# A change to a kernel

A Trainium2 kernel in raw Bass. Each change is traced through the code before it is run; then its result is given, and at the end why.

## The kernel

This version passes the check below. Parts that the changes do not touch are left out, as marked.

~~~python
from contextlib import ExitStack
import concourse.bass as bass
from concourse import mybir
from concourse.alu_op_type import AluOpType as ALU
ACT = mybir.ActivationFunctionType
F32 = mybir.dt.float32
F16 = mybir.dt.float16
BF16 = mybir.dt.bfloat16
I32 = mybir.dt.int32
U8 = mybir.dt.uint8
AX_X = mybir.AxisListType.X
ABSMAX = bass.bass_isa.ReduceOp.absmax
P = 128
# ... lines 14 to 18 left out
def at(start, size=1):
    return bass.ds(start, size)
# ... lines 21 to 23 left out
def wait_if(eng, semaphore, value):
    if not isinstance(value, int) or value > 0:
        eng.wait_ge(semaphore, value)
def run_first(eng, body):
    body(0, 0)
    body(1, 1)
    with eng.Fori(1, 4) as j:
        for u in range(2):
            body(2 * j + u, u)
    for i in range(8, 11):
        body(i, i % 2)
def run_second(eng, body):
    with eng.Fori(0, 5) as j:
        for u in range(2):
            body(2 * j + u, u)
    body(10, 0)
def flamingo_gated_block(nc, x, ctx_in, g_xattn, g_ffn, gate_q, gate_s, gate_z, gate_i,
                         up_q, up_s, up_z, up_i, down_q, down_s, down_z, down_i, out):
    B, S, D = x.shape
    INTER = gate_q.shape[1]
    GI, GD = gate_s.shape[0], down_s.shape[0]
    KT = D // P
    NT = -(-INTER // P)
    NPAD = NT * P
    HALF = B * S // 2
    BH = HALF // S
    LASTK = INTER - (NT - 1) * P
    TABLE = 2 * NPAD + D
    SCALE = float(S) ** -0.5
    assert S == P and D == 512 and HALF == 512 and KT == 4 and NT == 11 and GD <= 32
    with ExitStack() as stack:
        def sb(name, shape, dt):
            return stack.enter_context(nc.sbuf_tensor(name, shape, dt))
        def sem(name):
            return stack.enter_context(nc.semaphore(name))
        EARLY = B * D + 4 * 2 * D
        shared = sb("shared", [P, EARLY + TABLE], F32)
        ctx_sb = shared[:, 0:B * D].rearrange("p (b d) -> p b d", b=B)
        early = [shared[:, (B + 2 * n) * D:(B + 2 * n + 2) * D].rearrange("p (u d) -> p u d", u=2) for n in range(4)]
        query, ctxT, queryT, normed = early
        scale_rows = shared[:, EARLY:EARLY + TABLE]
        hidden = shared[:, 0:NT * B * S].bitcast(F16).rearrange("p (a i m) -> p a i m", a=2, i=NT)
        h_hi, h_lo = hidden[:, 0], hidden[:, 1]
        x_sb = sb("x_sb", [P, B, D], F32)
        nT_hi = sb("nT_hi", [P, KT, B * S], F16)
        nT_lo = sb("nT_lo", [P, KT, B * S], F16)
        qw = sb("qw", [P, 2, NPAD], I32)
        qd = sb("qd", [P, NT, D], I32)
# ... lines 72 to 87 stand in the diff
        h_f32 = work[:, 8 * D:10 * D].rearrange("p (u n) -> p u n", u=2)
        probs = sb("probs", [P, 2, P], F32)
# ... lines 90 to 96 stand in the diff
        top = sb("top", [P, 8], F32)
        top2 = sb("top2", [P, 16], F32)
        exp2 = top2[:, 0:3]
        inv2 = top2[:, 3:6]
        c_w = top2[:, 6:9]
        kappa = top2[:, 9:10]
        silu_scale = top2[:, 10:11]
        tau_a = top2[:, 11:12]
        tau = top2[:, 12:13]
        stats = sb("stats", [P, 2, B, 6], F32)
# ... lines 107 to 112 stand in the diff
        queryT_ps = [psum[:, 2], psum[:, 3]]
        score_ps = psum[:, 4, 0:P]
        value_ps = psum[:, 5]
        nT_ps = [psum[:, 6], psum[:, 7]]
        s_ps, z_ps = psum[:, 0:2], psum[:, 2:4]
        gate_ps = [psum[:, 4], psum[:, 5]]
        up_ps = [psum[:, 6], psum[:, 7]]
# ... lines 120 to 136 stand in the diff
        gathered, diff_made, w_formed, w_hi_made, w_lo_made = (sem(n) for n in ("gathered", "diff_made", "w_formed", "w_hi_made", "w_lo_made"))
        acc_ready, silu_made, h_formed, h_hi_made, h_lo_made = (sem(n) for n in ("acc_ready", "silu_made", "h_formed", "h_hi_made", "h_lo_made"))
        down_ready, out_formed, stored = sem("down_ready"), sem("out_formed"), sem("stored")
# ... lines 140 to 164 stand in the diff
            sp.wait_ge(stored, 16 * B)
        @block.gpsimd
# ... lines 167 to 172 stand in the diff
                               pattern=[[-1, P]], channel_multiplier=1).then_inc(ident_made, 1)
# ... lines 174 to 207 stand in the diff
                                   w_hi[:, at(i), :, :].rearrange("p a t n -> p (a t n)"), ALU.subtract).then_inc(w_lo_made, 1)
            def low_w_down(i, u):
                pool.wait_ge(w_hi_made, NT + i + 1)
                pool.tensor_tensor(flat(wd[:, at(i), 1]), w_f32[:, u, 0:D], flat(wd[:, at(i), 0]), ALU.subtract).then_inc(w_lo_made, 1)
            def low_h(half, i, u):
                n = half * NT + i
                pool.wait_ge(h_hi_made, n + 1)
                pool.tensor_tensor(flat(h_lo[:, at(i), half * HALF:(half + 1) * HALF]), h_f32[:, u, :],
                                   flat(h_hi[:, at(i), half * HALF:(half + 1) * HALF]), ALU.subtract).then_inc(h_lo_made, 1)
            def first_half(i, u):
                if not isinstance(i, int) or i + 2 < NT:
                    low_w_gate_up(i + 2, u)
                low_h(0, i, u)
            def second_half(i, u):
                low_w_down(i, u ^ 1)
                low_h(1, i, u ^ 1)
            low_w_gate_up(0, 0)
            low_w_gate_up(1, 1)
            run_first(pool, first_half)
            run_second(pool, second_half)
        @block.vector
        def _(dve):
            def ln_stats(ln, b):
                n = mv_count[ln, b]
                if ln == 0:
                    dve.wait_ge(x_in[b], 16)
                else:
                    dve.wait_ge(x2_made, b + 1)
# ... lines 236 to 247 stand in the diff
                dve.wait_ge(max_made, b + 1)
                dve.tensor_scalar(smax[:, 1, b:b + 1], smax[:, 0, b:b + 1], SCALE, None, ALU.mult).then_inc(bias_made, 1)
            def normalise(b):
                dve.wait_ge(exp_made, b + 1)
                dve.reciprocal(smax[:, 3, b:b + 1], smax[:, 2, b:b + 1]).then_inc(inv_made, 1)
                dve.wait_ge(inv_made, b + 1)
                dve.tensor_scalar(probs[:, b % 2, :], probs[:, b % 2, :], smax[:, 3, b:b + 1], None, ALU.mult).then_inc(probs_made, 1)
            def residual(b):
                dve.wait_ge(valued, b + 1)
                if b == 0:
                    dve.wait_ge(tanh_made, 1)
# ... lines 259 to 287 stand in the diff
                for n, (lo, hi) in enumerate(((0, a), (a, bb), (bb, bb + GD * D // P))):
                    dve.tensor_reduce(top[:, n:n + 1], scale_flat[:, lo:hi], AX_X, ALU.max,
                                      apply_absolute_value=True).then_inc(own_top, 1)
            def scalars():
                dve.wait_ge(all_top, 1)
                dve.tensor_scalar(top[:, 3:6], top[:, 3:6], FLOOR, None, ALU.max).then_inc(scalar_step, 1)
                dve.wait_ge(scalar_step, 1)
                dve.tensor_scalar(exp2.bitcast(I32), top[:, 3:6].bitcast(I32), 0x7F800000, None, ALU.bitwise_and).then_inc(scalar_step, 1)
                dve.wait_ge(scalar_step, 2)
                dve.reciprocal(inv2, exp2).then_inc(scalar_step, 1)
                dve.wait_ge(scalar_step, 3)
                dve.tensor_scalar(c_w, inv2, 2.0 ** WBITS, None, ALU.mult).then_inc(scalars_made, 1)
                dve.tensor_scalar(kappa, inv2[:, 0:1], 2.0 ** KBITS, None, ALU.mult).then_inc(scalars_made, 1)
                dve.tensor_scalar(silu_scale, exp2[:, 0:1], 2.0 ** -(XBITS + WBITS), None, ALU.mult).then_inc(scalars_made, 1)
                dve.scalar_tensor_tensor(out=tau_a, in0=exp2[:, 0:1], scalar=2.0 ** -(XBITS + 2 * WBITS + KBITS), in1=exp2[:, 1:2],
                                         op0=ALU.mult, op1=ALU.mult).then_inc(scalar_step, 1)
                dve.wait_ge(scalar_step, 4)
                dve.wait_ge(tanh_made, 1)
                dve.scalar_tensor_tensor(out=tau, in0=tau_a, scalar=exp2[:, 2:3], in1=tanhs[:, 1:2],
                                         op0=ALU.mult, op1=ALU.mult).then_inc(scalars_made, 1)
            def unpack_gate_up():
                dve.wait_ge(qw_in, 64)
                dve.wait_ge(rows_cleared, 3)
                dve.tensor_scalar(qw[0:64, :, :], qw[0:64, :, :], 0x0F0F0F0F, None, ALU.bitwise_and).then_inc(qw_unpacked, 1)
                dve.tensor_scalar(qw[64:P, :, :], qw[64:P, :, :], 4, 0x0F0F0F0F, ALU.logical_shift_right, ALU.bitwise_and).then_inc(qw_unpacked, 1)
            def zeros():
                dve.wait_ge(zeros_in, 48)
                zb = zq[:, :].bitcast(U8)
# ... lines 316 to 375 stand in the diff
                for tb in range(2):
                    nib = qw[:, tb, :].bitcast(U8)
                    dve.tensor_tensor(diff[:, tb * D:(tb + 1) * D].rearrange("p (t n) -> p t n", t=KT),
                                      nib.rearrange("p (n t) -> p t n", t=KT)[:, :, at(i * P, P)], z_ps[:, tb, :].rearrange("p (t n) -> p t n", t=KT),
                                      ALU.subtract).then_inc(diff_made, 1)
                for tb in range(2):
                    dve.wait_ge(diff_made, 2 * i + tb + 1)
                    wait_if(dve, w_lo_made, i - 1)
                    dve.scalar_tensor_tensor(out=w_f32[:, u, tb * D:(tb + 1) * D], in0=diff[:, tb * D:(tb + 1) * D], scalar=c_w[:, tb:tb + 1],
                                             in1=s_ps[:, tb, :], op0=ALU.mult, op1=ALU.mult).then_inc(w_formed, 1)
            def dequant_down(i, u):
                dve.wait_ge(gathered, NT + i + 1)
                dve.wait_ge(w_formed, 2 * NT + i)
                dve.tensor_tensor(diff[:, 0:D], flat(qd[:, at(i), :]), zd_ps, ALU.subtract).then_inc(diff_made, 1)
                dve.wait_ge(diff_made, 2 * NT + i + 1)
                dve.wait_ge(w_lo_made, NT + i - 1)
                dve.scalar_tensor_tensor(out=w_f32[:, u, 0:D], in0=diff[:, 0:D], scalar=c_w[:, 2:3], in1=sd_ps,
                                         op0=ALU.mult, op1=ALU.mult).then_inc(w_formed, 1)
            def form_hidden(n, u):
                dve.wait_ge(silu_made, n + 1)
                wait_if(dve, h_lo_made, n - 1)
                dve.scalar_tensor_tensor(out=h_f32[:, u, :], in0=silu[:, u, :], scalar=kappa, in1=up_ps[u],
                                         op0=ALU.mult, op1=ALU.mult).then_inc(h_formed, 1)
# ... lines 399 to 411 stand in the diff
            dve.wait_ge(qd_in, 16 * NT)
            dve.tensor_scalar(qd[:, :, :], qd[:, :, :], lane[:, 2:3], lane[:, 3:4], ALU.logical_shift_right, ALU.bitwise_and).then_inc(qd_unpacked, 1)
            dve.wait_ge(qd_unpacked, 1)
            run_second(dve, second_half)
            with dve.Fori(0, B) as m:
                dve.wait_ge(down_ready, m + 1)
                row = flat(x_sb[:, at(m), :])
                dve.scalar_tensor_tensor(out=row, in0=flat(psum[:, at(m), :]), scalar=tau, in1=row,
# ... lines 420 to 450 stand in the diff
                    act.wait_ge(valued, b - 1)
                act.activation(probs[:, b % 2, :], score_ps, ACT.Exp, bias=smax[:, 1, b:b + 1], scale=SCALE,
                               accum_out=smax[:, 2, b:b + 1]).then_inc(exp_made, 1)
            def n_high(b):
# ... lines 455 to 468 stand in the diff
            def high_w_down(i, u):
                act.wait_ge(w_formed, 2 * NT + i + 1)
                act.activation(flat(wd[:, at(i), 0]), w_f32[:, u, 0:D], ACT.Copy).then_inc(w_hi_made, 1)
            def gate_silu(n, u):
                act.wait_ge(acc_ready, n + 1)
                wait_if(act, h_formed, n - 1)
                act.activation(silu[:, u, :], gate_ps[u], ACT.Silu, scale=silu_scale).then_inc(silu_made, 1)
            def high_h(half, i, u):
                act.wait_ge(h_formed, half * NT + i + 1)
                act.activation(flat(h_hi[:, at(i), half * HALF:(half + 1) * HALF]), h_f32[:, u, :], ACT.Copy).then_inc(h_hi_made, 1)
            def first_half(i, u):
                if not isinstance(i, int) or i + 2 < NT:
                    high_w_gate_up(i + 2, u)
                gate_silu(i, u)
                high_h(0, i, u)
            def second_half(i, u):
                high_w_down(i, u ^ 1)
                gate_silu(NT + i, u ^ 1)
                high_h(1, i, u ^ 1)
            high_w_gate_up(0, 0)
            high_w_gate_up(1, 1)
            act.wait_ge(scalars_made, 4)
            run_first(act, first_half)
            run_second(act, second_half)
        @block.tensor
        def _(pe):
            def turn(b):
                pe.wait_ge(ctx_loaded[b], 16)
                if b >= 2:
                    pe.wait_ge(turned_copied, 2 * (b - 1))
                for t in range(KT):
                    pe.transpose(ctxT_ps[b % 2][:, t * P:(t + 1) * P], ctx_sb[:, b, t * P:(t + 1) * P], ident[:, :])
                pe.wait_ge(query_made, b + 1)
                for t in range(KT):
                    mm = pe.transpose(queryT_ps[b % 2][:, t * P:(t + 1) * P], query[:, b % 2, t * P:(t + 1) * P], ident[:, :])
                mm.then_inc(turned, 1)
            def scores(b):
                pe.wait_ge(turned_copied, 2 * (b + 1))
                if b:
                    pe.wait_ge(exp_made, b)
                for t in range(KT):
                    mm = pe.matmul(score_ps, queryT[:, b % 2, t * P:(t + 1) * P], ctxT[:, b % 2, t * P:(t + 1) * P],
                                   start=(t == 0), stop=(t == KT - 1))
                mm.then_inc(scored, 1)
            def values(b):
                pe.wait_ge(probs_made, b + 1)
                if b:
                    pe.wait_ge(x2_made, b)
                pe.matmul(value_ps, probs[:, b % 2, :], ctx_sb[:, b, :], start=True, stop=True).then_inc(valued, 1)
            def turn_normed(b):
                pe.wait_ge(normed_made, b + 1)
                if b >= 2:
                    pe.wait_ge(n_lo_made, b - 1)
                for t in range(KT):
                    mm = pe.transpose(nT_ps[b % 2][:, t * P:(t + 1) * P], normed[:, b % 2, t * P:(t + 1) * P], ident[:, :])
                mm.then_inc(n_turned, 1)
# ... lines 525 to 553 stand in the diff
                    pe.wait_ge(w_lo_made, i + 1)
                wait_if(pe, h_formed, n - 1)
                tok = slice(half * HALF, (half + 1) * HALF)
                for tb, acc in enumerate((gate_ps[u], up_ps[u])):
                    for t in range(KT):
                        hi = flat(w_hi[:, at(i), tb, t * P:(t + 1) * P])
                        lo = flat(w_lo[:, at(i), tb, t * P:(t + 1) * P])
                        pe.matmul(acc, hi, nT_hi[:, t, tok], start=(t == 0), stop=False)
                        pe.matmul(acc, hi, nT_lo[:, t, tok], start=False, stop=False)
                        mm = pe.matmul(acc, lo, nT_hi[:, t, tok], start=False, stop=(t == KT - 1))
                mm.then_inc(acc_ready, 1)
            def first_half(i, u):
                if not isinstance(i, int) or i + 2 < NT:
# ... lines 567 to 575 stand in the diff
            gather_gate_up(1)
            pe.wait_ge(n_lo_made, B)
            run_first(pe, first_half)
            run_second(pe, second_half)
            pe.wait_ge(w_lo_made, 2 * NT)
            for half in range(2):
                pe.wait_ge(h_lo_made, (half + 1) * NT)
                with pe.Fori(half * BH, (half + 1) * BH) as m:
                    acc = flat(psum[:, at(m), :])
                    for i in range(NT):
                        hi = flat(h_hi[:, i:i + 1, at(m * P, P)])
                        lo = flat(h_lo[:, i:i + 1, at(m * P, P)])
                        pe.matmul(acc, hi, wd[:, i, 0], start=(i == 0), stop=False)
                        pe.matmul(acc, hi, wd[:, i, 1], start=False, stop=False)
                        mm = pe.matmul(acc, lo, wd[:, i, 0], start=False, stop=(i == NT - 1))
                    mm.then_inc(down_ready, 1)
_INS = ["x", "ctx_4096", "g_xattn", "g_ffn"] + [f"L0_ffn_{m}_{part}" for m in ("gate", "up", "down")
                                                 for part in ("qweight", "scales", "qzeros", "g_idx")]
_OUTS = [((8, 128, 512), "float32")]
def kernel(**inputs):
    import numpy as _np
    import concourse.bacc as _bacc
    from concourse import mybir as _mybir
    from concourse.bass_utils import run_bass_kernel_spmd as _run
    nc = _bacc.Bacc("TRN2", target_bir_lowering=False, num_devices=1)
    arrays, args = {}, []
    for name in _INS:
        a = _np.ascontiguousarray(inputs[name])
        arrays[f"in_{name}_dram"] = a
        args.append(nc.dram_tensor(f"in_{name}_dram", a.shape, _mybir.dt.from_np(a.dtype), kind="ExternalInput").ap())
    for n, (shape, dtype) in enumerate(_OUTS):
        dt = _mybir.dt.from_np(_np.dtype(dtype))
        args.append(nc.dram_tensor(f"out_{n}_dram", shape, dt, kind="ExternalOutput").ap())
    flamingo_gated_block(nc, *args)
    r = _run(nc, [arrays], core_ids=[0])
    return r.results[0]["out_0_dram"]
~~~

## The check

Each version is built for the chip and then run in the instruction-level simulator with its race detector on. The run must end, and the outputs must be finite and agree with the reference within bounds. A version can fail by a data race, a semaphore race, a deadlock, NaN or inf, wrong values, a read of memory that it has not written, or a refusal by the build. The simulator fills memory that was never written with NaN and refuses most reads of bytes that still belong to an earlier tile.

## Change 1, to the kernel above

~~~diff
--- before.py
+++ after.py
@@ -72,16 +72,15 @@
         wd = qd[:, :, :].bitcast(F16).rearrange("p i (a n) -> p i a n", a=2)
         w_hi = sb("w_hi", [P, NT, 2, KT * P], F16)
         w_lo = sb("w_lo", [P, NT, 2, KT * P], F16)
-        table = sb("table", [P, TABLE], BF16)
+        table_s = sb("table_s", [P, TABLE], BF16)
+        table_z = sb("table_z", [32, TABLE], BF16)
         ZW = (2 * INTER + D) // 8
         zq = sb("zq", [P, ZW], I32)
         z8 = sb("z8", [P, TABLE], U8)
-        oh_s = sb("oh_s", [P, 2 * D + NPAD], BF16)
-        oh_z = sb("oh_z", [P, 2 * D + NPAD], BF16)
+        onehot = sb("onehot", [P, 2 * D + NPAD], BF16)
         work = sb("work", [P, 10 * D], F32)
-        IDX = 2 * D + INTER
-        idx_i = work[:, 0:IDX].bitcast(I32)
-        idx_f = work[:, 5 * D:5 * D + IDX]
+        idx_i = [work[:, 0:2 * D].bitcast(I32), scale_rows[:, 0:INTER].bitcast(I32)]
+        idx_f = [work[:, 2 * D:4 * D], scale_rows[:, INTER:2 * INTER]]
         w_f32 = work[:, 0:4 * D].rearrange("p (u n) -> p u n", u=2)
         diff = work[:, 4 * D:6 * D]
         silu = work[:, 6 * D:8 * D].rearrange("p (u n) -> p u n", u=2)
@@ -90,7 +89,7 @@
         ident = sb("ident", [P, P], F32)
         scale_flat = sb("scale_flat", [P, 2 * GI * INTER // P + GD * D // P], F32)
         lane = sb("lane", [P, 4], I32)
-        pick = sb("pick", [P, 2], F32)
+        pick = sb("pick", [P, 1], F32)
         half_pow = sb("half_pow", [P, 1], F32)
         gates = sb("gates", [P, 2], F32)
         tanhs = sb("tanhs", [P, 2], F32)
@@ -107,6 +106,7 @@
         mv = sb("mv", [P, 2, B, 2], F32)
         veps = sb("veps", [P, 2, B], F32)
         rstd = sb("rstd", [P, 2, B], F32)
+        shift = sb("shift", [P, 2, B], F32)
         smax = sb("smax", [P, 4, B], F32)
         psum = stack.enter_context(nc.psum_tensor("psum", [P, 8, 512], F32))
         ctxT_ps = [psum[:, 0], psum[:, 1]]
@@ -120,17 +120,18 @@
         sd_ps, zd_ps = psum[:, 0], psum[:, 2]
         x_in = [sem(f"x_in{b}") for b in range(B)]
         ctx_loaded = [sem(f"ctx_loaded{b}") for b in range(B)]
-        gates_in, flat_in, rows_in, zeros_in, idx_in = (sem(n) for n in ("gates_in", "flat_in", "rows_in", "zeros_in", "idx_in"))
+        gates_in, flat_in, rows_in, zeros_in, idx_in, idx_down_in = (sem(n) for n in ("gates_in", "flat_in", "rows_in", "zeros_in", "idx_in", "idx_down_in"))
         qw_in, qd_in = sem("qw_in"), sem("qd_in")
         const_made, ident_made, rows_cleared = sem("const_made"), sem("ident_made"), sem("rows_cleared")
         lane_made = sem("lane_made")
-        stats_made, mv_made, veps_made, rstd_made = sem("stats_made"), sem("mv_made"), sem("veps_made"), sem("rstd_made")
+        stats_made, mv_made, veps_made, rstd_made, shift_made = (sem(n) for n in ("stats_made", "mv_made", "veps_made", "rstd_made", "shift_made"))
         normed_made, query_made = sem("normed_made"), sem("query_made")
         turned, turned_copied = sem("turned"), sem("turned_copied")
         scored, max_made, bias_made, exp_made = sem("scored"), sem("max_made"), sem("bias_made"), sem("exp_made")
         inv_made, probs_made, valued, x2_made = sem("inv_made"), sem("probs_made"), sem("valued"), sem("x2_made")
         n_turned, n_hi_made, n_lo_made = sem("n_turned"), sem("n_hi_made"), sem("n_lo_made")
-        split_step, zeros_step, zeros_made = sem("split_step"), sem("zeros_step"), sem("zeros_made")
+        part1_made, rest1_made, part2_made, part3_made = (sem(n) for n in ("part1_made", "rest1_made", "part2_made", "part3_made"))
+        zeros_step, zeros_made = sem("zeros_step"), sem("zeros_made")
         idx_step, onehot_made = sem("idx_step"), sem("onehot_made")
         qw_unpacked, qd_unpacked = sem("qw_unpacked"), sem("qd_unpacked")
         own_top, all_top, scalar_step, scalars_made, tanh_made = (sem(n) for n in ("own_top", "all_top", "scalar_step", "scalars_made", "tanh_made"))
@@ -140,25 +141,40 @@
         block = stack.enter_context(nc.Block())
         def column(vec, lo, n):
             return bass.AP(tensor=vec.tensor, offset=vec.offset + lo, ap=[[0, P], [1, n]])
-        ln_order = [(0, 0), (0, 1)]
-        for s in range(B + 2):
-            ln_order += [(0, s + 2)] * (s + 2 < B) + [(1, s - 1)] * (0 <= s - 1 < B)
+        CHUNKS = [(n, min(n + 6 * P, TABLE)) for n in range(0, TABLE, 6 * P)]
+        SPLIT_AT = 3
+        ln_order = [(0, 0), (0, 1), (0, 2)]
+        for s in range(B + 1):
+            ln_order += [(0, s + 3)] * (s + 3 < B) + [(1, s - 1)] * (s >= 1)
         mv_count = {key: n + 1 for n, key in enumerate(ln_order)}
         @block.sync
         def _(sp):
+            a = GI * INTER // P
+            small = [(gates[:, 0:1], column(g_xattn, 0, 1), gates_in), (gates[:, 1:2], column(g_ffn, 0, 1), gates_in)]
+            small += [(scale_flat[:, lo:hi], src.rearrange("g n -> (g n)").rearrange("(p c) -> p c", p=P), flat_in)
+                      for lo, hi, src in ((0, a, gate_s), (a, 2 * a, up_s), (2 * a, 2 * a + GD * D // P, down_s))]
+            for r in (0, 64, 96):
+                small += [(scale_rows[r:r + GI, 0:INTER], gate_s, rows_in), (scale_rows[r:r + GI, NPAD:NPAD + INTER], up_s, rows_in),
+                          (scale_rows[r:r + GD, 2 * NPAD:TABLE], down_s, rows_in)]
+            small += [(qw[64 * h:64 * h + 64, tb, 0:INTER], src, qw_in)
+                      for h in range(2) for tb, src in enumerate((gate_q, up_q))]
+            small += [(zq[0:GI, 0:INTER // 8], gate_z, zeros_in), (zq[0:GI, INTER // 8:2 * INTER // 8], up_z, zeros_in),
+                      (zq[0:GD, 2 * INTER // 8:ZW], down_z, zeros_in)]
+            small += [(idx_i[0][:, 0:D], column(gate_i, 0, D), idx_in), (idx_i[0][:, D:2 * D], column(up_i, 0, D), idx_in)]
             for b in range(B):
                 sp.dma_start(x_sb[:, b, :], x[b]).then_inc(x_in[b], 16)
                 sp.dma_start(ctx_sb[:, b, :], ctx_in[b]).then_inc(ctx_loaded[b], 16)
                 if b == 1:
-                    for h in range(2):
-                        sp.dma_start(qw[64 * h:64 * h + 64, 0, 0:INTER], gate_q).then_inc(qw_in, 16)
-                        sp.dma_start(qw[64 * h:64 * h + 64, 1, 0:INTER], up_q).then_inc(qw_in, 16)
+                    sp.wait_ge(rows_cleared, 3)
+                for dst, src, landed in small[5 * (b - 1):5 * b] if 1 <= b < B - 1 else []:
+                    sp.dma_start(dst, src).then_inc(landed, 16)
+            assert len(small) <= 5 * (B - 2)
             for i in range(NT):
                 rows = min(P, INTER - i * P) // 8
                 src = bass.AP(tensor=down_q.tensor, offset=down_q.offset + 16 * i * D, ap=[[D, rows], [0, 8], [1, D]])
-                if i == NT - 1:
-                    sp.wait_ge(rows_cleared, 2)
                 sp.dma_start(qd[0:8 * rows, i, :], src).then_inc(qd_in, 16)
+            sp.wait_ge(part3_made, len(CHUNKS))
+            sp.dma_start(idx_i[1], column(down_i, 0, INTER)).then_inc(idx_down_in, 16)
             with sp.Fori(0, B) as m:
                 sp.wait_ge(out_formed, m + 1)
                 sp.dma_start(out[bass.ds(m, 1)].rearrange("a s d -> (a s) d"), x_sb[:, bass.ds(m, 1), :].rearrange("p a d -> p (a d)")).then_inc(stored, 16)
@@ -167,6 +183,7 @@
         def _(pool):
             pool.memset(scale_rows, 0.0).then_inc(rows_cleared, 1)
             pool.memset(qd[:, NT - 1, :], 0).then_inc(rows_cleared, 1)
+            pool.memset(table_z[:, :].bitcast(I32), 0).then_inc(const_made, 1)
             pool.memset(ident[:, :], 0.0).then_inc(ident_made, 1)
             pool.wait_ge(ident_made, 1)
             pool.affine_select(out=ident[:, :], in_=ident[:, :], compare_op=ALU.not_equal, fill=1.0, base=0,
@@ -174,34 +191,38 @@
             pool.memset(qw[:, :, INTER:NPAD], 0).then_inc(rows_cleared, 1)
             pool.iota(lane[:, 0:1], pattern=[[0, 1]], base=0, channel_multiplier=1).then_inc(const_made, 1)
             pool.memset(half_pow[:, :], -0.5).then_inc(const_made, 1)
-            def tables():
-                n = 0
-                for lo, hi in ((0, NPAD), (NPAD, 2 * NPAD), (2 * NPAD, TABLE)):
-                    yield lambda lo=lo, hi=hi: pool.tensor_copy(table[:, lo:hi], scale_rows[:, lo:hi])
-                    yield lambda lo=lo, hi=hi: pool.tensor_tensor(scale_rows[64:P, lo:hi], scale_rows[64:P, lo:hi], table[64:P, lo:hi], ALU.subtract)
-                    yield lambda lo=lo, hi=hi: pool.tensor_copy(table[64:P, lo:hi], scale_rows[64:P, lo:hi])
-                    yield lambda lo=lo, hi=hi: pool.tensor_tensor(table[96:P, lo:hi], scale_rows[96:P, lo:hi], table[96:P, lo:hi], ALU.subtract)
             def rstds(ln, b):
-                pool.wait_ge(mv_made, mv_count[ln, b])
+                n = mv_count[ln, b]
+                pool.wait_ge(mv_made, n)
                 pool.tensor_scalar(veps[:, ln, b:b + 1], mv[:, ln, b, 1:2], EPS, None, ALU.add).then_inc(veps_made, 1)
-                pool.wait_ge(veps_made, mv_count[ln, b])
+                pool.wait_ge(veps_made, n)
                 pool.tensor_tensor(rstd[:, ln, b:b + 1], veps[:, ln, b:b + 1], half_pow[:, :], ALU.pow).then_inc(rstd_made, 1)
-            pieces = list(tables())
-            done = 0
+                pool.wait_ge(rstd_made, n)
+                pool.tensor_scalar(shift[:, ln, b:b + 1], mv[:, ln, b, 0:1], rstd[:, ln, b:b + 1], -1.0,
+                                   ALU.mult, ALU.mult).then_inc(shift_made, 1)
+            def rest1(c):
+                lo, hi = CHUNKS[c]
+                pool.wait_ge(part1_made, c + 1)
+                pool.tensor_tensor(scale_rows[64:P, lo:hi], scale_rows[64:P, lo:hi], table_s[64:P, lo:hi], ALU.subtract).then_inc(rest1_made, 1)
+                pool.wait_ge(rest1_made, c + 1)
+            def rest2(c):
+                lo, hi = CHUNKS[c]
+                pool.wait_ge(part2_made, c + 1)
+                pool.tensor_tensor(table_s[96:P, lo:hi], scale_rows[96:P, lo:hi], table_s[96:P, lo:hi], ALU.subtract).then_inc(part3_made, 1)
+                pool.wait_ge(part3_made, c + 1)
+            pool.wait_ge(const_made, 3)
             for n, (ln, b) in enumerate(ln_order):
-                if n == 0:
-                    pool.wait_ge(const_made, 2)
                 rstds(ln, b)
-                if n == 3:
-                    pool.wait_ge(rows_in, 16 * 9)
+                if n == 5:
                     pool.wait_ge(own_top, 3)
                     pool.partition_all_reduce(top[:, 3:6], top[:, 0:3], P, ABSMAX).then_inc(all_top, 1)
-                if n >= 3 and done < len(pieces):
-                    pool.wait_ge(rstd_made, n + 1)
-                    pieces[done]().then_inc(split_step, 1)
-                    done += 1
-                    pool.wait_ge(split_step, done)
-            assert done == len(pieces)
+                c = b + 1 - SPLIT_AT
+                if ln == 1 and 0 <= c <= len(CHUNKS):
+                    pool.wait_ge(shift_made, n + 1)
+                    if c >= 1:
+                        rest2(c - 1)
+                    if c < len(CHUNKS):
+                        rest1(c)
             def low_w_gate_up(i, u):
                 pool.wait_ge(w_hi_made, i + 1)
                 pool.tensor_tensor(w_lo[:, at(i), :, :].rearrange("p a t n -> p (a t n)"), w_f32[:, u, :],
@@ -236,12 +257,6 @@
                 dve.bn_stats(stats[:, ln, b, :], x_sb[:, b, :]).then_inc(stats_made, 1)
                 dve.wait_ge(stats_made, n)
                 dve.bn_aggr(mv[:, ln, b, :], stats[:, ln, b, :]).then_inc(mv_made, 1)
-            def make_query(b):
-                dve.wait_ge(rstd_made, mv_count[0, b])
-                if b >= 2:
-                    dve.wait_ge(turned, b - 1)
-                dve.tensor_scalar(query[:, b % 2, :], x_sb[:, b, :], mv[:, 0, b, 0:1], rstd[:, 0, b:b + 1],
-                                  ALU.subtract, ALU.mult).then_inc(query_made, 1)
             def score_max(b):
                 dve.wait_ge(scored, b + 1)
                 dve.tensor_reduce(smax[:, 0, b:b + 1], score_ps, AX_X, ALU.max, negate=True).then_inc(max_made, 1)
@@ -259,29 +274,18 @@
                 dve.wait_ge(query_made, b + 1)
                 dve.scalar_tensor_tensor(out=x_sb[:, b, :], in0=value_ps, scalar=tanhs[:, 0:1], in1=x_sb[:, b, :],
                                          op0=ALU.mult, op1=ALU.add).then_inc(x2_made, 1)
-            def make_normed(b):
-                dve.wait_ge(rstd_made, mv_count[1, b])
-                if b >= 2:
-                    dve.wait_ge(n_turned, b - 1)
-                dve.tensor_scalar(normed[:, b % 2, :].rearrange("p (t h r) -> p t h r", t=KT, h=2),
-                                  x_sb[:, b, :].rearrange("p (r t h) -> p t h r", t=KT, h=2), mv[:, 1, b, 0:1], rstd[:, 1, b:b + 1],
-                                  ALU.subtract, ALU.mult).then_inc(normed_made, 1)
             def n_low(b):
                 dve.wait_ge(n_hi_made, b + 1)
                 dve.scalar_tensor_tensor(out=nT_lo[:, :, b * S:(b + 1) * S], in0=nT_ps[b % 2].rearrange("p (t m) -> p t m", t=KT),
                                          scalar=2.0 ** XBITS, in1=nT_hi[:, :, b * S:(b + 1) * S],
                                          op0=ALU.mult, op1=ALU.subtract).then_inc(n_lo_made, 1)
             def lanes():
-                dve.wait_ge(const_made, 1)
+                dve.wait_ge(const_made, 3)
                 dve.tensor_scalar(lane[:, 1:2], lane[:, 0:1], 31, None, ALU.bitwise_and).then_inc(lane_made, 1)
                 dve.tensor_scalar(lane[:, 2:3], lane[:, 0:1], 7, 2, ALU.bitwise_and, ALU.logical_shift_left).then_inc(lane_made, 1)
-                dve.memset(pick[:, 1:2], -1.0).then_inc(lane_made, 1)
                 dve.memset(lane[:, 3:4], 15).then_inc(lane_made, 1)
-                dve.wait_ge(lane_made, 4)
-                dve.tensor_copy(pick[:, 0:1], lane[:, 1:2]).then_inc(lane_made, 1)
-                dve.tensor_copy(pick[32:64, 1:2], lane[32:64, 1:2]).then_inc(lane_made, 1)
-                dve.wait_ge(lane_made, 6)
-                dve.memset(pick[32:64, 0:1], -1.0).then_inc(lane_made, 1)
+                dve.wait_ge(lane_made, 3)
+                dve.tensor_copy(pick[:, :], lane[:, 1:2]).then_inc(lane_made, 1)
             def own_tops():
                 dve.wait_ge(flat_in, 48)
                 a, bb = GI * INTER // P, 2 * GI * INTER // P
@@ -316,60 +320,48 @@
                 two = z8[:, 0:2 * NPAD].rearrange("p (a n) -> p a n", a=2)[:, :, 0:INTER].rearrange("p a (b h) -> p a b h", h=2)
                 one = z8[:, 2 * NPAD:TABLE].rearrange("p (b h) -> p b h", h=2)
                 for h in range(2):
-                    dve.tensor_scalar(two[32:32 + GI, :, :, h], zb[32:32 + GI, 0:INTER].rearrange("p (a b) -> p a b", a=2),
+                    dve.tensor_scalar(two[0:GI, :, :, h], zb[0:GI, 0:INTER].rearrange("p (a b) -> p a b", a=2),
                                       4 * h, 15, ALU.logical_shift_right, ALU.bitwise_and).then_inc(zeros_step, 1)
-                    dve.tensor_scalar(one[32:32 + GD, :, h], zb[32:32 + GD, INTER:INTER + D // 2],
+                    dve.tensor_scalar(one[0:GD, :, h], zb[0:GD, INTER:INTER + D // 2],
                                       4 * h, 15, ALU.logical_shift_right, ALU.bitwise_and).then_inc(zeros_step, 1)
-                dve.wait_ge(zeros_step, 4)
-                dve.wait_ge(split_step, 12)
-                for tb in range(2):
-                    dve.tensor_scalar(table[32:32 + GI, tb * NPAD:tb * NPAD + INTER], z8[32:32 + GI, tb * NPAD:tb * NPAD + INTER],
-                                      1.0, None, ALU.add).then_inc(zeros_made, 1)
-                dve.tensor_scalar(table[32:32 + GD, 2 * NPAD:TABLE], z8[32:32 + GD, 2 * NPAD:TABLE], 1.0, None, ALU.add).then_inc(zeros_made, 1)
             def indices(part):
-                lo, hi, groups = ((0, 2 * D, GI), (2 * D, IDX, GD))[part]
-                dve.wait_ge(idx_in, 48)
-                dve.tensor_scalar(idx_f[:, lo:hi], idx_i[:, lo:hi], 0.0, float(groups), ALU.is_lt, ALU.mult).then_inc(idx_step, 1)
+                groups = (GI, GD)[part]
+                if part == 0:
+                    dve.wait_ge(idx_in, 32)
+                else:
+                    dve.wait_ge(idx_down_in, 16)
+                dve.tensor_scalar(idx_f[part], idx_i[part], 0.0, float(groups), ALU.is_lt, ALU.mult).then_inc(idx_step, 1)
                 dve.wait_ge(idx_step, 3 * part + 1)
-                dve.tensor_tensor(idx_f[:, lo:hi], idx_i[:, lo:hi], idx_f[:, lo:hi], ALU.add).then_inc(idx_step, 1)
+                dve.tensor_tensor(idx_f[part], idx_i[part], idx_f[part], ALU.add).then_inc(idx_step, 1)
                 dve.wait_ge(idx_step, 3 * part + 2)
-                dve.tensor_scalar(idx_f[:, lo:hi], idx_f[:, lo:hi], 0.0, float(groups - 1), ALU.max, ALU.min).then_inc(idx_step, 1)
+                dve.tensor_scalar(idx_f[part], idx_f[part], 0.0, float(groups - 1), ALU.max, ALU.min).then_inc(idx_step, 1)
             def onehots(part):
                 dve.wait_ge(idx_step, 3 * part + 3)
-                dve.wait_ge(lane_made, 7)
-                for n, oh in enumerate((oh_s, oh_z)):
-                    if part == 0:
-                        for tb in range(2):
-                            dve.tensor_scalar(oh[:, tb * D:(tb + 1) * D].rearrange("p (t h r) -> p t h r", t=KT, h=2),
-                                              idx_f[:, tb * D:(tb + 1) * D].rearrange("p (r t h) -> p t h r", t=KT, h=2),
-                                              pick[:, n:n + 1], None, ALU.is_equal).then_inc(onehot_made, 1)
-                    else:
-                        dve.memset(oh[:, IDX:2 * D + NPAD], 0.0).then_inc(onehot_made, 1)
-                        dve.tensor_scalar(oh[:, 2 * D:IDX], idx_f[:, 2 * D:IDX], pick[:, n:n + 1], None, ALU.is_equal).then_inc(onehot_made, 1)
-            extras = {0: [lanes, own_tops], 1: [unpack_gate_up], 2: [lambda: indices(0), scalars], 3: [lambda: onehots(0)],
-                      4: [lambda: indices(1)], 5: [lambda: onehots(1)], 8: [zeros]}
-            ln_stats(0, 0)
-            ln_stats(0, 1)
-            make_query(0)
-            make_query(1)
-            for s in range(B + 2):
-                if s + 2 < B:
-                    ln_stats(0, s + 2)
+                dve.wait_ge(lane_made, 4)
+                if part == 0:
+                    for tb in range(2):
+                        dve.tensor_scalar(onehot[:, tb * D:(tb + 1) * D].rearrange("p (t h r) -> p t h r", t=KT, h=2),
+                                          idx_f[0][:, tb * D:(tb + 1) * D].rearrange("p (r t h) -> p t h r", t=KT, h=2),
+                                          pick[:, :], None, ALU.is_equal).then_inc(onehot_made, 1)
+                else:
+                    dve.memset(onehot[:, 2 * D + INTER:2 * D + NPAD], 0.0).then_inc(onehot_made, 1)
+                    dve.tensor_scalar(onehot[:, 2 * D:2 * D + INTER], idx_f[1], pick[:, :], None, ALU.is_equal).then_inc(onehot_made, 1)
+            extras = {0: [lanes], 1: [own_tops], 3: [scalars, unpack_gate_up], 5: [zeros], 7: [lambda: indices(0)], 8: [lambda: onehots(0)]}
+            for b in range(3):
+                ln_stats(0, b)
+            for s in range(B + 3):
+                if s >= 3:
+                    n_low(s - 3)
+                if s + 3 < B:
+                    ln_stats(0, s + 3)
+                for piece in extras.get(s, []):
+                    piece()
                 if s < B:
                     score_max(s)
-                if 0 <= s - 1 < B:
+                    normalise(s)
+                if 1 <= s <= B:
                     residual(s - 1)
                     ln_stats(1, s - 1)
-                if s < B:
-                    normalise(s)
-                if s + 2 < B:
-                    make_query(s + 2)
-                if 0 <= s - 2 < B:
-                    n_low(s - 2)
-                if 0 <= s - 1 < B:
-                    make_normed(s - 1)
-                for piece in extras.get(s, []):
-                    piece()
             def dequant_gate_up(i, u):
                 dve.wait_ge(gathered, i + 1)
                 wait_if(dve, w_formed, 2 * i)
@@ -399,13 +391,18 @@
             def first_half(i, u):
                 if not isinstance(i, int) or i + 2 < NT:
                     dequant_gate_up(i + 2, u)
+                if isinstance(i, int) and i == 0:
+                    indices(1)
+                if isinstance(i, int) and i == 1:
+                    onehots(1)
+                    dve.wait_ge(onehot_made, 4)
                 form_hidden(i, u)
             def second_half(i, u):
                 dequant_down(i, u ^ 1)
                 form_hidden(NT + i, u ^ 1)
             dve.wait_ge(qw_unpacked, 2)
             dve.wait_ge(scalars_made, 4)
-            dve.wait_ge(onehot_made, 8)
+            dve.wait_ge(onehot_made, 2)
             dequant_gate_up(0, 0)
             dequant_gate_up(1, 1)
             run_first(dve, first_half)
@@ -420,31 +417,37 @@
                                          op0=ALU.mult, op1=ALU.add).then_inc(out_formed, 1)
         @block.scalar
         def _(act):
-            act.dma_start(gates[:, 0:1], column(g_xattn, 0, 1)).then_inc(gates_in, 16)
-            act.dma_start(gates[:, 1:2], column(g_ffn, 0, 1)).then_inc(gates_in, 16)
-            a = GI * INTER // P
-            act.dma_start(scale_flat[:, 0:a], gate_s.rearrange("g n -> (g n)").rearrange("(p c) -> p c", p=P)).then_inc(flat_in, 16)
-            act.dma_start(scale_flat[:, a:2 * a], up_s.rearrange("g n -> (g n)").rearrange("(p c) -> p c", p=P)).then_inc(flat_in, 16)
-            act.dma_start(scale_flat[:, 2 * a:], down_s.rearrange("g n -> (g n)").rearrange("(p c) -> p c", p=P)).then_inc(flat_in, 16)
-            act.dma_start(idx_i[:, 0:D], column(gate_i, 0, D)).then_inc(idx_in, 16)
-            act.dma_start(idx_i[:, D:2 * D], column(up_i, 0, D)).then_inc(idx_in, 16)
-            act.dma_start(idx_i[:, 2 * D:IDX], column(down_i, 0, INTER)).then_inc(idx_in, 16)
-            act.dma_start(zq[32:32 + GI, 0:INTER // 8], gate_z).then_inc(zeros_in, 16)
-            act.dma_start(zq[32:32 + GI, INTER // 8:2 * INTER // 8], up_z).then_inc(zeros_in, 16)
-            act.dma_start(zq[32:32 + GD, 2 * INTER // 8:ZW], down_z).then_inc(zeros_in, 16)
-            act.wait_ge(rows_cleared, 1)
-            for r in (0, 64, 96):
-                act.dma_start(scale_rows[r:r + GI, 0:INTER], gate_s).then_inc(rows_in, 16)
-                act.dma_start(scale_rows[r:r + GI, NPAD:NPAD + INTER], up_s).then_inc(rows_in, 16)
-                act.dma_start(scale_rows[r:r + GD, 2 * NPAD:TABLE], down_s).then_inc(rows_in, 16)
-            act.wait_ge(gates_in, 32)
-            act.activation(tanhs[:, :], gates[:, :], ACT.Tanh).then_inc(tanh_made, 1)
             def copies(b):
                 act.wait_ge(turned, b + 1)
                 if b >= 2:
                     act.wait_ge(scored, b - 1)
                 act.activation(ctxT[:, b % 2, :], ctxT_ps[b % 2], ACT.Copy).then_inc(turned_copied, 1)
                 act.activation(queryT[:, b % 2, :], queryT_ps[b % 2], ACT.Copy).then_inc(turned_copied, 1)
+            def make_query(b):
+                act.wait_ge(shift_made, mv_count[0, b])
+                if b >= 2:
+                    act.wait_ge(turned, b - 1)
+                act.activation(query[:, b % 2, :], x_sb[:, b, :], ACT.Identity, bias=shift[:, 0, b:b + 1],
+                               scale=rstd[:, 0, b:b + 1]).then_inc(query_made, 1)
+            def make_normed(b):
+                act.wait_ge(shift_made, mv_count[1, b])
+                if b >= 2:
+                    act.wait_ge(n_turned, b - 1)
+                act.activation(normed[:, b % 2, :].rearrange("p (t h r) -> p t h r", t=KT, h=2),
+                               x_sb[:, b, :].rearrange("p (r t h) -> p t h r", t=KT, h=2), ACT.Identity,
+                               bias=shift[:, 1, b:b + 1], scale=rstd[:, 1, b:b + 1]).then_inc(normed_made, 1)
+            def part1(c):
+                lo, hi = CHUNKS[c]
+                act.wait_ge(rows_in, 16 * 9)
+                act.activation(table_s[:, lo:hi], scale_rows[:, lo:hi], ACT.Copy).then_inc(part1_made, 1)
+            def part2(c):
+                lo, hi = CHUNKS[c]
+                act.wait_ge(rest1_made, c + 1)
+                act.activation(table_s[64:P, lo:hi], scale_rows[64:P, lo:hi], ACT.Copy).then_inc(part2_made, 1)
+            def zero_rows():
+                act.wait_ge(zeros_step, 4)
+                for lo, hi, g in ((0, INTER, GI), (NPAD, NPAD + INTER, GI), (2 * NPAD, TABLE, GD)):
+                    act.activation(table_z[0:g, lo:hi], z8[0:g, lo:hi], ACT.Copy, bias=1.0).then_inc(zeros_made, 1)
             def exponentials(b):
                 act.wait_ge(bias_made, b + 1)
                 if b >= 2:
@@ -455,14 +458,28 @@
                 act.wait_ge(n_turned, b + 1)
                 act.activation(nT_hi[:, :, b * S:(b + 1) * S], nT_ps[b % 2].rearrange("p (t m) -> p t m", t=KT),
                                ACT.Copy, scale=2.0 ** XBITS).then_inc(n_hi_made, 1)
+            make_query(0)
+            make_query(1)
             copies(0)
-            for s in range(B + 2):
+            act.wait_ge(gates_in, 32)
+            act.activation(tanhs[:, :], gates[:, :], ACT.Tanh).then_inc(tanh_made, 1)
+            for s in range(B + 3):
+                if s >= 3:
+                    n_high(s - 3)
+                if 2 <= s < B + 2:
+                    make_normed(s - 2)
+                if s + 1 < B:
+                    copies(s + 1)
+                if s + 2 < B:
+                    make_query(s + 2)
                 if s < B:
                     exponentials(s)
-                if 0 <= s - 2:
-                    n_high(s - 2)
-                if s + 1 < B:
-                    copies(s + 1)
+                if 0 < s - SPLIT_AT <= len(CHUNKS):
+                    part2(s - SPLIT_AT - 1)
+                if 0 <= s - SPLIT_AT < len(CHUNKS):
+                    part1(s - SPLIT_AT)
+                if s == 7:
+                    zero_rows()
             def high_w_gate_up(i, u):
                 act.wait_ge(w_formed, 2 * i + 2)
                 act.activation(w_hi[:, at(i), :, :].rearrange("p a t n -> p (a t n)"), w_f32[:, u, :], ACT.Copy).then_inc(w_hi_made, 1)
@@ -525,29 +542,29 @@
             pe.wait_ge(ident_made, 2)
             turn(0)
             for s in range(B + 2):
+                if s + 1 < B:
+                    turn(s + 1)
                 if s < B:
                     scores(s)
-                if 0 <= s - 1 < B:
+                if 1 <= s <= B:
                     values(s - 1)
-                if 0 <= s - 2:
+                if s >= 2:
                     turn_normed(s - 2)
-                if s + 1 < B:
-                    turn(s + 1)
             def gather_gate_up(i):
                 wait_if(pe, w_formed, 2 * i)
                 for tb in range(2):
-                    cols = table[:, at(i * P + tb * NPAD, P)]
+                    scale_cols = table_s[:, at(i * P + tb * NPAD, P)]
+                    zero_cols = table_z[:, at(i * P + tb * NPAD, P)]
                     for t in range(KT):
                         k = slice(tb * D + t * P, tb * D + (t + 1) * P)
-                        pe.matmul(s_ps[:, tb, t * P:(t + 1) * P], oh_s[:, k], cols, start=True, stop=True)
-                        mm = pe.matmul(z_ps[:, tb, t * P:(t + 1) * P], oh_z[:, k], cols, start=True, stop=True)
+                        pe.matmul(s_ps[:, tb, t * P:(t + 1) * P], onehot[:, k], scale_cols, start=True, stop=True)
+                        mm = pe.matmul(z_ps[:, tb, t * P:(t + 1) * P], onehot[0:32, k], zero_cols, start=True, stop=True)
                 mm.then_inc(gathered, 1)
             def gather_down(i):
                 pe.wait_ge(w_formed, 2 * NT + i)
-                cols = table[:, 2 * NPAD:TABLE]
                 k = at(i * P + 2 * D, P)
-                pe.matmul(sd_ps, oh_s[:, k], cols, start=True, stop=True)
-                pe.matmul(zd_ps, oh_z[:, k], cols, start=True, stop=True).then_inc(gathered, 1)
+                pe.matmul(sd_ps, onehot[:, k], table_s[:, 2 * NPAD:TABLE], start=True, stop=True)
+                pe.matmul(zd_ps, onehot[0:32, k], table_z[:, 2 * NPAD:TABLE], start=True, stop=True).then_inc(gathered, 1)
             def gate_up(half, i, u):
                 n = half * NT + i
                 if half == 0:
@@ -567,9 +584,11 @@
                     gather_gate_up(i + 2)
                 gate_up(0, i, u)
             def second_half(i, u):
+                pe.wait_ge(onehot_made, 4)
                 gather_down(i)
                 gate_up(1, i, u ^ 1)
-            pe.wait_ge(onehot_made, 8)
+            pe.wait_ge(onehot_made, 2)
+            pe.wait_ge(part3_made, len(CHUNKS))
             pe.wait_ge(zeros_made, 3)
             pe.wait_ge(turned_copied, 2 * B)
             gather_gate_up(0)
~~~

### Trace

1. Hunks in order.
 - Allocation: `table` becomes `table_s` [128] and `table_z` [32]. `oh_s`/`oh_z` become `onehot`. The down index moves into `scale_rows`. `pick` shrinks and `shift` is new.
 - Semaphores: `idx_down_in`, `shift_made`, `part1_made`, `rest1_made`, `part2_made`, `part3_made` arrive; `split_step` goes.
 - SP: takes ScalarE's loads in a `small` list and adds the late `idx_i[1]` load.
 - GpSimd: `table_z` memset, `shift`, `rest1`/`rest2`.
 - VectorE: query and normed leave it; its loop is reordered and `indices(1)`/`onehots(1)` move into `first_half`.
 - ScalarE: gains `make_query`, `make_normed`, `part1`, `part2`, `zero_rows`.
 - PE: loop reordered; gathers use K=128 for scales and K=32 for zeros.

2. Space. NPAD = 1408, TABLE = 3328. `table_z` adds 6656 B per partition, one one-hot (2432 bf16) releases 4864 B, `shift` adds 64 B: net about +1.8 KiB. The large tiles sum to shared 46080, x_sb 16384, nT pair 16384, qw 11264, qd 22528, w pair 45056, tables 13312, zq about 1600, z8 3328, onehot 4864, work 20480, probs and ident 1536: about 202.8 thousand bytes, with small tiles about 204.3 thousand against about 212,800 usable. It fits, with over 8 KB spare.

3. SP list. Sizes: gates 2, flat 3, rows 9, qw 4, zeros 3, idx 2, so 23 ≤ 30. Slices run for b=1..6: 0:5, then 5:10, up to 20:23. Each semaphore is awaited at its full total (32, 48, 144, 64, 48, 32). Was the `rows_cleared` 2 wait before the last `qd` load lost? `sp.wait_ge(rows_cleared, 3)` at b=1 precedes both it and the scale rows on the same queue, which covers it.

4. LN order. `ln_order` is (0,0),(0,1),(0,2),(0,3),(0,4),(1,0),(0,5),(1,1)… VectorE does three stats, then at s=0 (0,3), at s=1 (0,4) then (1,0), at s=8 (1,7). The counts agree. n==5 is (1,0). `own_tops` runs at VectorE s=1 before that statistic, and `scalars` waits for `all_top` at s=3, so the reduce has its inputs and no loop forms.

5. `shift` = mean·rstd·(−1) after `rstd_made` n; ScalarE computes x·rstd + shift with `Identity`. The Trainium skill's ScalarE page gives func(scale·in+bias), with [128,1] pointers permitted, so the value equals (x−mean)·rstd. `make_query` waits `shift_made`, which follows both `rstd` and `shift`.

6. Attention schedule, first trip. ScalarE makes queries 0 and 1; PE `turn(0)` yields turned 1; `copies(0)` gives turned_copied 2. At s=0 PE `turn(1)` needs query_made 2; `scores(0)` needs 2 copies. VectorE's maximum gives bias, ScalarE's `copies(1)` and `make_query(2)` (shift 3, turned 1) precede `exponentials(0)`, then `normalise(0)`. Nothing there needs a later trip.

7. Middle trip s=4. ScalarE: `n_high(1)` needs turn_normed(1), PE s=3; `make_normed(2)` needs stats (1,2), VectorE s=3; `copies(5)` needs PE `turn(5)`, whose query 5 was made at ScalarE s=3; `make_query(6)` needs (0,6), VectorE s=3. VectorE: `n_low(1)` waits ScalarE's n_high(1), `residual(3)` waits PE values(3), which needs probs 3 and x2_made 3 from trip 3. PE `turn_normed(2)` needs n_lo_made 1, from VectorE s=3. No cycle.

8. Buffer reuse. query[b%2] waits turned b−1; normed waits n_turned b−1; probs waits valued b−1; `residual` overwrites x_sb only after query_made b+1. nT banks 6 and 7: PE's turn waits n_lo_made, and VectorE reads after ScalarE through n_hi_made. No two engines meet in one bank. Last trip: n_high and n_low reach 7 at s=10, make_normed reaches 7 at s=9, PE turn_normed reaches 7 at s=9.

9. Splitting. CHUNKS: 0, 768, 1536, 2304, 3072, five in all. ScalarE does part1(c) at s=c+3 and part2(c) at s=c+4. GpSimd at (1,b) has c=b−2: b=2 rest1(0); b=3 rest2(0), rest1(1); b=7 c=5, rest2(4). Could GpSimd stall ScalarE? At b=3 rest2(0) needs ScalarE's part2(0) at s=4, and ScalarE before that needs shift (1,2) and (0,6); both precede (1,3) in `ln_order`. part2(0) needs rest1_made 1 from GpSimd's previous stop. It advances. For (1,7), `make_normed(7)` needs from GpSimd only shift, already issued.

10. Values of the split: rows 0 hold the first bf16 part; rows 64+ first hold it, then bf16 of the remainder; rows 96+ become remainder minus its bf16. Rows 32–63 are the memset zeros copied by part1, so the one-hot matching there adds nothing. In-place `table_s[96:P]` is elementwise.

11. Zeros. `zq`, `z8` and `table_z` all start at partition 0. `zero_rows` waits `zeros_step` 4. Is the GpSimd memset of `table_z` ordered before ScalarE's write? VectorE's `lanes` waits const_made 3 before `zeros`, so transitively yes. z+1 ≤ 16 is exact in bf16. Pads stay zero. `Copy` with `bias=1.0`: the skill's formula carries the bias, and an immediate is a permitted form; builder handling of it is the small uncertainty left.

12. One-hots. onehot_made: two from part 0, two from part 1. PE waits 2, then 4 before `gather_down`; VectorE waits 2 before overwriting idx in `work` through `w_f32`. lane_made totals 4 and every wait matches.

13. Down index in `scale_rows`: columns 0:INTER and INTER:2·INTER ≤ 2816 < 3328. SP loads after part3_made 5, which follows each part1, rest1 and part2 access. VectorE writes idx_f[1] after idx_down_in, so behind it too. `hidden` spans float columns 0..11264 and `scale_rows` starts at 8192: the overlap is h_lo for i ≥ 5 (5632 + 512·i). Could GpSimd's `low_h(0,5)` hit an index still read? VectorE waits onehot_made 4 at i=1 before `form_hidden(1)`, and low_h(0,5) needs h_formed 6 through ScalarE. Closed.

14. Deadlock at i=0: `indices(1)` follows dequant 2 and needs only SP's load, which needs part3_made 5, already required by PE's gathers. SP's `qd` loads ahead of it wait for nothing further.

15. PSUM for gathers: s in banks 0–1 with K=128, z in banks 2–3 with K=32, and turned_copied 16 precedes. Gate and up banks wait n_lo_made 8, which follows the last residual and exponential.

16. Weighing: no ordering gap, cycle or wrong row was found. The riskiest new access is the down index inside `scale_rows`, closed by `sp.wait_ge(part3_made, len(CHUNKS))` on one side and `dve.wait_ge(onehot_made, 4)` on the other. The forecast is a pass.

Verdict before the run: it passes the check (chance of passing: 83 in 100).

### Result

The version passed the check.

## Why change 1 passed

A near version deadlocked:

~~~text
DeadlockException: Deadlock detected!
simulate(): machine quiescent with 17 timeline(s) still parked — deadlock:
  Core 0: PL waits for ACT, ACT waits for PL.
  The program has branches, so an instruction said to be still to come may never run.
  Core 0: PL is stuck at I-181 (TensorTensor, kernel.py:206): split_step (Sem148) is 0 and must be >= 1. ACT I-953 (Activation, kernel.py:441) would add 1, but comes 18 instructions after I-926, where ACT is stuck; 23 more instructions would add to it.
  Core 0: ACT is stuck at I-926 (Activation, kernel.py:432): shift_made (Sem132) i
~~~

From that version to this one (the hunks that bear on the fault; 3 others are left out):

~~~diff
--- before.py
+++ after.py
@@ -141,6 +142,6 @@
         def column(vec, lo, n):
             return bass.AP(tensor=vec.tensor, offset=vec.offset + lo, ap=[[0, P], [1, n]])
-        CHUNKS = [(n, min(n + 5 * P, TABLE)) for n in range(0, TABLE, 5 * P)]
-        FIRST_SPLIT = 5
+        CHUNKS = [(n, min(n + 6 * P, TABLE)) for n in range(0, TABLE, 6 * P)]
+        SPLIT_AT = 3
         ln_order = [(0, 0), (0, 1), (0, 2)]
         for s in range(B + 1):
@@ -200,13 +201,14 @@
                 pool.tensor_scalar(shift[:, ln, b:b + 1], mv[:, ln, b, 0:1], rstd[:, ln, b:b + 1], -1.0,
                                    ALU.mult, ALU.mult).then_inc(shift_made, 1)
-            def split(c, part):
+            def rest1(c):
                 lo, hi = CHUNKS[c]
-                pool.wait_ge(split_step, 4 * c + 2 * part + 1)
-                if part == 0:
-                    pool.tensor_tensor(scale_rows[64:P, lo:hi], scale_rows[64:P, lo:hi], table_s[64:P, lo:hi], ALU.subtract).then_inc(split_step, 1)
-                else:
-                    pool.tensor_tensor(table_s[96:P, lo:hi], scale_rows[96:P, lo:hi], table_s[96:P, lo:hi], ALU.subtract).then_inc(split_step, 1)
-                pool.wait_ge(split_step, 4 * c + 2 * part + 2)
-            pieces = [(c, part) for c in range(len(CHUNKS)) for part in range(2)]
+                pool.wait_ge(part1_made, c + 1)
+                pool.tensor_tensor(scale_rows[64:P, lo:hi], scale_rows[64:P, lo:hi], table_s[64:P, lo:hi], ALU.subtract).then_inc(rest1_made, 1)
+                pool.wait_ge(rest1_made, c + 1)
+            def rest2(c):
+                lo, hi = CHUNKS[c]
+                pool.wait_ge(part2_made, c + 1)
+                pool.tensor_tensor(table_s[96:P, lo:hi], scale_rows[96:P, lo:hi], table_s[96:P, lo:hi], ALU.subtract).then_inc(part3_made, 1)
+                pool.wait_ge(part3_made, c + 1)
             pool.wait_ge(const_made, 3)
             for n, (ln, b) in enumerate(ln_order):
@@ -215,9 +217,11 @@
                     pool.wait_ge(own_top, 3)
                     pool.partition_all_reduce(top[:, 3:6], top[:, 0:3], P, ABSMAX).then_inc(all_top, 1)
-                if n >= FIRST_SPLIT and pieces:
+                c = b + 1 - SPLIT_AT
+                if ln == 1 and 0 <= c <= len(CHUNKS):
                     pool.wait_ge(shift_made, n + 1)
-                    split(*pieces.pop(0))
-            for piece in pieces:
-                split(*piece)
+                    if c >= 1:
+                        rest2(c - 1)
+                    if c < len(CHUNKS):
+                        rest1(c)
             def low_w_gate_up(i, u):
                 pool.wait_ge(w_hi_made, i + 1)
@@ -433,13 +437,12 @@
                                x_sb[:, b, :].rearrange("p (r t h) -> p t h r", t=KT, h=2), ACT.Identity,
                                bias=shift[:, 1, b:b + 1], scale=rstd[:, 1, b:b + 1]).then_inc(normed_made, 1)
-            def split(c):
+            def part1(c):
                 lo, hi = CHUNKS[c]
-                if c == 0:
-                    act.wait_ge(rows_in, 16 * 9)
-                else:
-                    act.wait_ge(split_step, 4 * c)
-                act.activation(table_s[:, lo:hi], scale_rows[:, lo:hi], ACT.Copy).then_inc(split_step, 1)
-                act.wait_ge(split_step, 4 * c + 2)
-                act.activation(table_s[64:P, lo:hi], scale_rows[64:P, lo:hi], ACT.Copy).then_inc(split_step, 1)
+                act.wait_ge(rows_in, 16 * 9)
+                act.activation(table_s[:, lo:hi], scale_rows[:, lo:hi], ACT.Copy).then_inc(part1_made, 1)
+            def part2(c):
+                lo, hi = CHUNKS[c]
+                act.wait_ge(rest1_made, c + 1)
+                act.activation(table_s[64:P, lo:hi], scale_rows[64:P, lo:hi], ACT.Copy).then_inc(part2_made, 1)
             def zero_rows():
                 act.wait_ge(zeros_step, 4)
@@ -472,6 +475,8 @@
                 if s < B:
                     exponentials(s)
-                if 0 <= s - 4 < len(CHUNKS):
-                    split(s - 4)
+                if 0 < s - SPLIT_AT <= len(CHUNKS):
+                    part2(s - SPLIT_AT - 1)
+                if 0 <= s - SPLIT_AT < len(CHUNKS):
+                    part1(s - SPLIT_AT)
                 if s == 7:
                     zero_rows()
~~~

The easiest break is GpSimd waiting for a ScalarE chunk that stands behind a `shift` GpSimd has not issued. Both queues run in order, so each must issue what the other's earlier instructions need.

The near version broke this. GpSimd split from `n >= FIRST_SPLIT` with 5, at (1,0), after issuing six shifts. `split(0, 0)` waits `split_step` 1, which ScalarE's `split(0)` adds at s=4 (`split(s - 4)`). At s=3 ScalarE's `make_normed(1)` waits `shift_made` 8, since (1,1) is eighth in `ln_order`. The message shows this: PL stuck at I-181 with `split_step` 0, ACT stuck at I-926 on `shift_made`, and I-953, which would add 1, 18 instructions after I-926. The printed value is cut off; 8 comes from the code, and `make_normed(1)` is the likely call.

Now `c = b + 1 - SPLIT_AT` with `if ln == 1 and 0 <= c <= len(CHUNKS)` puts `rest1(0)` at (1,2), ten shifts issued. ScalarE's `part1(0)` at s=3 needs at most shift 8. At (1,3), twelve issued, `rest2(0)` and `rest1(1)` need ScalarE at s=4, which asks for shifts 10 and 9. The last, `rest2(4)` at (1,7), meets `part2(4)` at s=8. The rule is cyclic waiting between in-order queues, from code and message.

On a chip. No chip run of this version is shown, and a pass in the simulator leaves that open.

The trace in hindsight. The forecast was right. Step 9 decided it: it placed `part1` at s=c+3 and `part2` at s=c+4 and compared the shifts ScalarE needs with those issued before GpSimd stops. It worked out `rest2(0)` but not the first stop, `rest1(0)` at (1,2) against `part1(0)`; the same count closes that, 8 needed and 10 issued. Step 11's doubt about `ACT.Copy` with `bias=1.0` is settled for build and simulator only. Step 2's total, about 204.3 thousand bytes, rests partly on estimated small tiles, since GI and INTER are not printed; the build accepted the space.

To carry over. When work is divided between two in-order queues that also feed each other, check at each cross wait how many of the partner's inputs have been issued against how many the partner needs before its increment.
